# Reordered start of the adaLN block: split modulation weights, input loads moved to the sync queue, gate rows computed after the first score units, early Exp table load

A Trainium2 kernel in raw Bass, reviewed for correctness before it was run.

## The reference

~~~python
import numpy as np
import jax
import jax.numpy as jnp
def _softmax(x, axis=-1):
    return jax.nn.softmax(x, axis=axis)
def _gelu(x):
    return jax.nn.gelu(x, approximate=True)
def _silu(x):
    return jax.nn.silu(x)
def _sigmoid(x):
    return jax.nn.sigmoid(x)
def _layernorm(x, axis=-1, eps=1e-05):
    m = jnp.mean(x, axis=axis, keepdims=True)
    v = jnp.var(x, axis=axis, keepdims=True)
    return (x - m) / jnp.sqrt(v + eps)
def _scatter_add(tgt, idx, src, axis=0):
    return tgt.at[idx].add(src)
def _segment_sum(src, seg, n):
    return jax.ops.segment_sum(src, seg, n)
kernel_name = 'mk_adaln_d1_jaxref_r8_4f4051'
def setup_inputs(seed: int=0):
    np.random.seed(seed)
    _w = jnp.asarray
    def _L0_attn_setup():
        import jax, jax.numpy as jnp
        import numpy as np
        DIM = 256
        NUM_HEADS = 16
        HEAD_DIM = DIM // NUM_HEADS
        WINDOW_SIZE = 384
        SCALE = HEAD_DIM ** (-0.5)
        NEG_INF = -1000000000.0
        def _window_mask(q_len: int, kv_len: int) -> jnp.ndarray:
            i = jnp.arange(q_len)[:, None]
            j = jnp.arange(kv_len)[None, :]
            start = jnp.maximum(0, kv_len - WINDOW_SIZE + i)
            allowed = (j >= start) & (j <= i)
            return ~allowed
        key = jax.random.key(seed)
        ks = jax.random.split(key, 6)
        B, N = (2, 256)
        x = jax.random.normal(ks[0], (B, N, DIM), dtype=jnp.float32)
        w_init = 0.02
        Wq = jax.random.normal(ks[1], (DIM, DIM), dtype=jnp.float32) * w_init
        Wk = jax.random.normal(ks[2], (DIM, DIM), dtype=jnp.float32) * w_init
        Wv = jax.random.normal(ks[3], (DIM, DIM), dtype=jnp.float32) * w_init
        Wo = jax.random.normal(ks[4], (DIM, DIM), dtype=jnp.float32) * w_init
        zeros = jnp.zeros((DIM,), dtype=jnp.float32)
        return {'x': x, 'Wq': Wq, 'bq': zeros, 'Wk': Wk, 'bk': zeros, 'Wv': Wv, 'bv': zeros, 'Wo': Wo, 'bo': zeros}
    _L0_attn_in = _L0_attn_setup()
    def _L0_ffn_setup():
        import jax, jax.numpy as jnp
        import numpy as np
        E, TOPK, H, I, NSH = (8, 2, 256, 640, 2)
        B, S = (2, 128)
        key = jax.random.key(seed)
        ks = jax.random.split(key, 8)
        sc = 0.02
        return {'x': jax.random.normal(ks[0], (B, S, H), dtype=jnp.float32), 'w_router': jax.random.normal(ks[1], (E, H), dtype=jnp.float32), 'wg': jax.random.normal(ks[2], (E, I, H), dtype=jnp.float32) * sc, 'wu': jax.random.normal(ks[3], (E, I, H), dtype=jnp.float32) * sc, 'wd': jax.random.normal(ks[4], (E, H, I), dtype=jnp.float32) * sc, 'sg': jax.random.normal(ks[5], (NSH, I, H), dtype=jnp.float32) * sc, 'su': jax.random.normal(ks[6], (NSH, I, H), dtype=jnp.float32) * sc, 'sd': jax.random.normal(ks[7], (NSH, H, I), dtype=jnp.float32) * sc}
    _L0_ffn_in = _L0_ffn_setup()
    _L0_c = _w((lambda *s: np.random.randn(*s).astype(np.float32) * 0.05)(4, 256))
    _L0_wmod = _w((lambda *s: np.random.randn(*s).astype(np.float32) * 0.05)(256, 6 * 256) * 256 ** (-0.5))
    _d = {'L0_attn_x': _L0_attn_in['x'], 'L0_attn_Wq': _L0_attn_in['Wq'], 'L0_attn_bq': _L0_attn_in['bq'], 'L0_attn_Wk': _L0_attn_in['Wk'], 'L0_attn_bk': _L0_attn_in['bk'], 'L0_attn_Wv': _L0_attn_in['Wv'], 'L0_attn_bv': _L0_attn_in['bv'], 'L0_attn_Wo': _L0_attn_in['Wo'], 'L0_attn_bo': _L0_attn_in['bo'], 'L0_ffn_w_router': _L0_ffn_in['w_router'], 'L0_ffn_wg': _L0_ffn_in['wg'], 'L0_ffn_wu': _L0_ffn_in['wu'], 'L0_ffn_wd': _L0_ffn_in['wd'], 'L0_ffn_sg': _L0_ffn_in['sg'], 'L0_ffn_su': _L0_ffn_in['su'], 'L0_ffn_sd': _L0_ffn_in['sd'], 'L0_c': _L0_c, 'L0_wmod': _L0_wmod}
    _x0 = _d['L0_attn_x']
    _d['L0_attn_x'] = jax.random.normal(jax.random.fold_in(jax.random.key(seed), 1), (4, 256, 256), dtype=_x0.dtype)
    del _x0
    return _d
def reference(L0_attn_x, L0_attn_Wq, L0_attn_bq, L0_attn_Wk, L0_attn_bk, L0_attn_Wv, L0_attn_bv, L0_attn_Wo, L0_attn_bo, L0_ffn_w_router, L0_ffn_wg, L0_ffn_wu, L0_ffn_wd, L0_ffn_sg, L0_ffn_su, L0_ffn_sd, L0_c, L0_wmod):
    def _L0_attn_ref(x, Wq, bq, Wk, bk, Wv, bv, Wo, bo):
        import jax, jax.numpy as jnp
        import numpy as np
        DIM = 256
        NUM_HEADS = 16
        HEAD_DIM = DIM // NUM_HEADS
        WINDOW_SIZE = 384
        SCALE = HEAD_DIM ** (-0.5)
        NEG_INF = -1000000000.0
        def _window_mask(q_len: int, kv_len: int) -> jnp.ndarray:
            i = jnp.arange(q_len)[:, None]
            j = jnp.arange(kv_len)[None, :]
            start = jnp.maximum(0, kv_len - WINDOW_SIZE + i)
            allowed = (j >= start) & (j <= i)
            return ~allowed
        B, N, C = x.shape
        H, D = (NUM_HEADS, HEAD_DIM)
        q = (x @ Wq.T + bq).reshape(B, N, H, D).transpose(0, 2, 1, 3)
        k = (x @ Wk.T + bk).reshape(B, N, H, D).transpose(0, 2, 1, 3)
        v = (x @ Wv.T + bv).reshape(B, N, H, D).transpose(0, 2, 1, 3)
        scores = jnp.einsum('bhqd,bhkd->bhqk', q, k) * SCALE
        mask = _window_mask(N, N)
        scores = jnp.where(mask[None, None], NEG_INF, scores)
        attn = jax.nn.softmax(scores, axis=-1)
        out = jnp.einsum('bhqk,bhkd->bhqd', attn, v)
        out = out.transpose(0, 2, 1, 3).reshape(B, N, C)
        return out @ Wo.T + bo
    def _L0_ffn_ref(x, w_router, wg, wu, wd, sg, su, sd):
        import jax, jax.numpy as jnp
        import numpy as np
        E, TOPK, H, I, NSH = (8, 2, 256, 640, 2)
        B, S = (2, 128)
        b, s, h = x.shape
        xt = x.reshape(-1, h)
        T = xt.shape[0]
        logits = jnp.einsum('th,eh->te', xt.astype(jnp.float32), w_router.astype(jnp.float32))
        scores = jax.nn.sigmoid(logits)
        topk_w, topk_i = jax.lax.top_k(scores, TOPK)
        topk_w = topk_w / jnp.sum(topk_w, axis=-1, keepdims=True)
        comb = jnp.zeros((T, E), dtype=xt.dtype)
        comb = comb.at[jnp.arange(T)[:, None], topk_i].add(topk_w.astype(xt.dtype))
        gate = jax.nn.silu(jnp.einsum('th,eih->tei', xt, wg))
        up = jnp.einsum('th,eih->tei', xt, wu)
        expert_out = jnp.einsum('tei,ehi->teh', gate * up, wd)
        out = jnp.einsum('te,teh->th', comb, expert_out)
        sgate = jax.nn.silu(jnp.einsum('th,jih->tji', xt, sg))
        sup = jnp.einsum('th,jih->tji', xt, su)
        out = out + jnp.einsum('tji,jhi->th', sgate * sup, sd)
        return out.reshape(b, s, h)
    x = L0_attn_x
    mod = (_silu(L0_c) @ L0_wmod).reshape(L0_c.shape[0], 6, 1, -1)
    sa, ca, ga, sb, cb, gb = (mod[:, 0], mod[:, 1], mod[:, 2], mod[:, 3], mod[:, 4], mod[:, 5])
    ga = (2 * (ga >= 0) - 1) * jnp.maximum(jnp.abs(ga), 0.25)
    gb = (2 * (gb >= 0) - 1) * jnp.maximum(jnp.abs(gb), 0.25)
    h = _layernorm(x, axis=-1) * (1 + ca) + sa
    x = x + ga * _L0_attn_ref(h, L0_attn_Wq, L0_attn_bq, L0_attn_Wk, L0_attn_bk, L0_attn_Wv, L0_attn_bv, L0_attn_Wo, L0_attn_bo)
    h = _layernorm(x, axis=-1) * (1 + cb) + sb
    x = x + gb * _L0_ffn_ref(h, L0_ffn_w_router, L0_ffn_wg, L0_ffn_wu, L0_ffn_wd, L0_ffn_sg, L0_ffn_su, L0_ffn_sd)
    return x
_drawn_inputs = setup_inputs
def setup_inputs(seed=0):
    import zlib
    import numpy as np
    out = dict(_drawn_inputs(seed))
    spreads = {'L0_attn_bq': (0.0, 0.8),
     'L0_attn_bk': (0.0, 0.8),
     'L0_attn_bv': (0.0, 0.8),
     'L0_attn_bo': (0.0, 0.331)}
    factors = {'L0_attn_Wq': 8.0,
     'L0_attn_Wk': 8.0,
     'L0_attn_Wv': 8.0,
     'L0_attn_Wo': 6.371,
     'L0_ffn_w_router': 8.0,
     'L0_ffn_wg': 8.0,
     'L0_ffn_wu': 8.0,
     'L0_ffn_wd': 8.0,
     'L0_ffn_sg': 6.048,
     'L0_ffn_su': 5.98,
     'L0_ffn_sd': 5.981}
    for name, (base, spread) in spreads.items():
        noise = np.random.default_rng([zlib.crc32(name.encode()), seed]).standard_normal(out[name].shape)
        drawn = base * np.exp(spread * noise) if base else spread * noise
        out[name] = jnp.asarray(drawn.astype(out[name].dtype))
    for name, factor in factors.items():
        out[name] = (out[name] * factor).astype(out[name].dtype)
    return out
~~~

## The kernel before

This version passed the check below.

Parts that the change does not touch are left out, as marked.

~~~python
import concourse.bass as bass
from concourse import mybir
from contextlib import ExitStack
B, N, C = 4, 256, 256
H, D = 16, 16
P = 128
T = B * N
NT = T // P
TB = N // P
KC = C // P
GH = 4
G = H // GH
E, NSH, I = 8, 2, 640
IT = I // P
TC = 512
NCH = T // TC
SCALE = float(D) ** -0.5
NEG_INF = -1.0e9
EPS = 1e-5
SA, CA, GA, SB, CB, GB = range(6)
WC = 2 * KC * P + C
TOPK = 2
SW = 2 * P
STEPS = TOPK * T // SW + E - 1
LATE_FROM = 3
SHARED_AT = (E - 1, E - 3)
UN = 2 * B
HD = D + 1
VS = (H - 1) * HD + P
STR = P // GH
FLOOR = -3.0e38
EXP_MAX = 87.0
def adaln_block_kernel(nc, x, c_t, wmod, wqk, bqk, low_rows, wv, bv, wo, bo, wr, experts, shared, out):
# ... lines 34 to 37 left out
    ALU = mybir.AluOpType
    ACT = mybir.ActivationFunctionType
    AX = mybir.AxisListType
    ds = bass.ds
    x_tiles = x.rearrange("(n p) c -> p n c", p=P)
    out_tiles = out.rearrange("(n p) c -> p n c", p=P)
    ctx = ExitStack()
    with ctx:
        def sb(name, shape, dt=fp32, where=ctx):
            return where.enter_context(nc.sbuf_tensor(name, shape, dt))
        def sem(name):
            return ctx.enter_context(nc.semaphore(name))
        ident = sb("ident", [P, P])
        x_sb = sb("x_sb", [P, NT, C])
        gb_b = sb("gb_b", [P, B, C])
        stats = sb("stats", [P, NT, 6])
        mv = sb("mv", [P, NT, 2])
        var_eps = sb("var_eps", [P, NT])
        rstd = sb("rstd", [P, NT])
        half = sb("half", [P, TB])
        cand = sb("cand", [P, NT, E])
        thr = sb("thr", [P, E, T // SW])
        before = sb("before", [P, E, E])
        step_no = sb("step_no", [1, STEPS, E])
        upper = sb("upper", [P, P], bf16)
        ones = sb("ones", [P, P], bf16)
        wr_hi = sb("wr_hi", [P, KC, P], f32r)
        wr_lo = sb("wr_lo", [P, KC, P], f32r)
        xg = sb("xg", [P, TB, C])
        a5 = ExitStack()
        xt_hi, xt_lo = ([sb("xt_" + part, [P, KC, SW], f32r, where=a5)] for part in ("hi", "lo"))
        a5.close()
        lg_t = sb("lg_t", [E, T])
        rt = {n: sb("r_" + n, [P, NT, E]) for n in ("z", "e", "p", "s", "eq1", "t1", "m1", "s2", "eq2", "t2", "m2", "slot", "u1", "u2")}
        rv = {n: sb("r_" + n, [P, NT]) for n in ("v1", "i1", "v2", "i2", "den", "rden", "c1", "c2", "f1", "f2")}
        chosen = sb("chosen", [P, NT, E], bf16)
# ... lines 74 to 94 left out
        y_shared = sb("y_shared", [P, NT, C], where=a3)
        xt_hi.append(sb("xt_hi_odd", [P, KC, SW], f32r, where=a3))
        xt_lo.append(sb("xt_lo_odd", [P, KC, SW], f32r, where=a3))
        a3.close()
        h_hi = sb("h_hi", [P, KC, T], f32r)
        h_lo = sb("h_lo", [P, KC, T], f32r)
        a1 = ExitStack()
        bv_b = sb("bv_b", [P, C], where=a1)
        wqk_raw = sb("wqk_raw", [P, G, 2 * KC * P], where=a1)
        bqk_sb = sb("bqk_sb", [P, 3, G], where=a1)
        low_sb = sb("low_sb", [P, 1], where=a1)
        mask = sb("mask", [P, 3 * P], where=a1)
        zeros = sb("zeros", [P, C], where=a1)
        wqk_hi = sb("wqk_hi", [P, 2 * KC * P], f32r, where=a1)
        wqk_lo = sb("wqk_lo", [P, 2 * KC * P], f32r, where=a1)
        q_sub = sb("q_sub", [P, T], f32r, where=a1)
        q_st = sb("q_st", [P, T], f32r, where=a1)
        k_parts = sb("k_parts", [P, 2, T], f32r, where=a1)
        kd = sb("kd", [P, 2, GH, T], f32r, where=a1)
        SR, TR = 4, 2
        a0 = ExitStack()
        mod_sb = sb("mod_sb", [P, 2, KC, B], where=a0)
        wmod_sb = sb("wmod_sb", [P, KC, 6 * C], where=a0)
        ct_sb = sb("ct_sb", [P, KC, B], where=a0)
        sc_sb = sb("sc_sb", [P, KC, B], where=a0)
        wr_sb = sb("wr_sb", [P, KC, P], where=a0)
        wv_raw = sb("wv_raw", [P, KC, C], where=a0)
        wv_hi = sb("wv_hi", [P, KC, C], f32r, where=a0)
        wv_lo = sb("wv_lo", [P, KC, C], f32r, where=a0)
        rows = sb("rows", [B, 2, C], where=a0)
        gate_abs = sb("gate_abs", [B, 2, C], where=a0)
        gate_sign = sb("gate_sign", [B, 2, C], where=a0)
        a0.close()
        p_sb = sb("p_sb", [P, SR, 6 * P], where=a1)
        rmax = sb("rmax", [P, SR, 4], where=a1)
        nmax = sb("nmax", [P, SR, 4], where=a1)
        p_t = sb("p_t", [P, TR, 6 * P], where=a1)
        rsum = sb("rsum", [P, TR, 4], where=a1)
        late_from = nc.sbuf_bytes_remaining
        attn = sb("attn", [P, NT, C], where=a1)
        a8 = ExitStack()
        rows_fin = sb("rows_fin", [B, 4, C], where=a8)
        a8.close()
        h_mean = sb("h_mean", [P, 2, TB, C], where=a1)
        y_gated = sb("y_gated", [P, 2, TB, C], where=a1)
        a7 = ExitStack()
        ot_hi = sb("ot_hi", [P, 2, TB * C], f32r, where=a7)
        ot_lo = sb("ot_lo", [P, 2, TB * C], f32r, where=a7)
        a7.close()
        xn = sb("xn", [P, NT, C], where=a1)
        ga_b = sb("ga_b", [P, B, C], where=a1)
# ... lines 146 to 148 left out
        wo_lo = sb("wo_lo", [P, KC, C], f32r, where=a1)
        bo_b = sb("bo_b", [P, C], where=a1)
        v_from = nc.sbuf_bytes_remaining
        v_sb = sb("v_sb", [P, NT, VS], where=a1)
# ... lines 153 to 168 left out
        ps = ctx.enter_context(nc.psum_tensor("ps", [P, 8, 512], fp32))
# ... lines 170 to 276 left out
        UE = NCH * IT
        QB = (0, 2 * P)
        slots_x = nc.dram_tensor("slots_x", (STEPS * SW, C), fp32).ap()
        slots_y = nc.dram_tensor("slots_y", (STEPS * SW, C), fp32).ap()
        rows_dram = nc.dram_tensor("rows_dram", (B, 4, C), fp32).ap()
        block = ctx.enter_context(nc.Block())
        def load_expert(sp, e):
            sp.dma_start(w_raw[:, e, :, :], experts[e].rearrange("p (i w) -> p i w", w=WC)).then_inc(s_we[e], 16)
        def load_shared(sp, j):
            sp.dma_start(w_raw[:, SHARED_AT[j], :, :], shared[j].rearrange("p (i w) -> p i w", w=WC)).then_inc(s_ws[j], 16)
        def step_of(dram, k):
            return dram[ds(k * SW, SW), :].rearrange("(t p) c -> p t c", p=P)
        @block.sync
        def _(sp):
            def load_x(b):
                sp.dma_start(x_sb[:, TB * b:TB * b + TB, :], x_tiles[:, TB * b:TB * b + TB, :]).then_inc(s_xload[b], 16)
            sp.sem_inc(s_yst, 16)
            load_x(0)
            load_x(1)
            sp.dma_start(wqk_raw[:, 0, :], wqk[:, 0, :]).then_inc(s_wqkl[0], 16)
            load_x(2)
            load_x(3)
            sp.dma_start(wv_raw[:, :, :], wv).then_inc(s_wvl, 16)
            sp.dma_start(wqk_raw[:, 1:G, :], wqk[:, 1:G, :]).then_inc(s_wqkl[1], 16)
            sp.dma_start(wo_raw[:, :, :], wo).then_inc(s_wol, 16)
            sp.wait_ge(s_kdz, 2)
            def k_to_strips(g):
                for ch in range(NCH):
                    sp.wait_ge(s_k, g * NCH + ch + 1)
                    for r in range(GH):
                        rows_r, tok = slice(STR * r, STR * r + STR), slice(ch * TC, (ch + 1) * TC)
                        sp.dma_start(kd[rows_r, :, r, tok].bitcast(fp32), k_parts[rows_r, :, tok].bitcast(fp32)).then_inc(s_kd[ch], 16)
            slots_by_row = slots_x.rearrange("(p r) c -> p r c", p=P)
            third = STEPS * SW // P // (G - 1)
            sp.wait_ge(s_zeros, 1)
            with sp.Fori(0, G - 1) as g:
                k_to_strips(g)
                sp.dma_start(slots_by_row[:, ds(g * third, third), :],
                             zeros[:, :].unsqueeze(1).to_broadcast([P, third, C])).then_inc(s_zero, 16)
# ... lines 316 to 355 left out
        def inverse_deviation(pool, k):
            t = slice(TB * (k % B), TB * (k % B) + TB)
            pool.wait_ge(s_mv, TB * (k + 1))
            pool.tensor_scalar(var_eps[:, t], mv[:, t, 1], EPS, None, ALU.add).then_inc(s_pstep, 1)
            pool.wait_ge(s_pstep, 4 + k if k < B else 7 + k)
            pool.tensor_tensor(rstd[:, t], var_eps[:, t], half[:, :], ALU.pow).then_inc(s_rstd, 1)
        @block.gpsimd
        def _(pool):
            pool.memset(ident[:, :], 0.0).then_inc(s_pstep, 1)
            pool.memset(mask[:, :], 0.0).then_inc(s_pstep, 1)
            pool.memset(half[:, :], -0.5).then_inc(s_pstep, 1)
            pool.memset(zeros[:, :], 0.0).then_inc(s_zeros, 1)
            pool.wait_ge(s_pstep, 3)
# ... lines 369 to 382 left out
            pool.memset(ones[:, :], 1.0).then_inc(s_const, 1)
            pool.wait_ge(s_wrs, 1)
            pool.tensor_tensor(wr_lo[:, :, :], wr_sb[:, :, :], wr_hi[:, :, :].bitcast(fp32), ALU.subtract).then_inc(s_wrs, 1)
            pool.wait_ge(s_wos, 1)
            pool.tensor_tensor(wo_lo[:, :, :], wo_raw[:, :, :], wo_hi[:, :, :].bitcast(fp32), ALU.subtract).then_inc(s_wos, 1)
# ... lines 388 to 398 left out
            pool.affine_select(out=upper[:, :], in_=upper[:, :], compare_op=ALU.is_ge, fill=0.0,
                               base=-1, pattern=[[1, P]], channel_multiplier=-1).then_inc(s_const, 1)
            pool.wait_ge(s_gstep, 7)
            pool.dma_start(rows_dram, rows_fin[:, :, :]).then_inc(s_rows, 16)
            pool.wait_ge(s_rows, 16)
            for i, dst in enumerate((ga_b, gb_b, sb_b, cb_b)):
                pool.dma_start(dst[:, :, :], rows_dram[:, i, :].partition_broadcast(P)).then_inc(s_gb, 16)
            pool.wait_ge(s_gb, 16 * 4)
            pool.wait_ge(s_small, 16 * 5)
            pool.tensor_tensor(y_gated.rearrange("p a t c -> p (a t) c"), ga_b[:, :, :],
                               bo_b[:, :].unsqueeze(1).to_broadcast([P, B, C]), ALU.mult).then_inc(s_xb, 1)
            pool.wait_ge(s_xb, 1)
            pool.wait_ge(s_xn, NT)
            for b in range(B):
                pool.tensor_tensor(x_sb[:, TB * b:TB * b + TB, :], x_sb[:, TB * b:TB * b + TB, :],
                                   y_gated.rearrange("p a t c -> p (a t) c")[:, b:b + 1, :].to_broadcast([P, TB, C]),
                                   ALU.add).then_inc(s_xb, 1)
            for b in range(B):
                inverse_deviation(pool, B + b)
# ... lines 418 to 424 left out
            for n in range(NT):
                for j in range(TOPK):
                    pool.indirect_dma_start(slots_x[:, :], bass.IndirectOffsetOnAxis(ap=slot_i[j][:, n:n + 1], axis=0),
                                            h_tok[:, n, :], None).then_inc(s_scat, 16)
            pool.wait_ge(s_sh, 2)
            for n in range(NT):
                pool.tensor_tensor(y_shared[:, n, :], y_shared[:, n, :], gb_b[:, n // TB, :], ALU.mult).then_inc(s_shg, 1)
            for n in range(NT):
                pool.wait_ge(s_shg, n + 1)
                pool.tensor_tensor(x_sb[:, n, :], x_sb[:, n, :], y_shared[:, n, :], ALU.add).then_inc(s_x3, 1)
            pool.wait_ge(s_steps, 2)
            full_steps = pool.value_load(step_i[0:1, STEPS:STEPS + 1], min_val=1, max_val=STEPS)
# ... lines 437 to 450 left out
        def ln_norm(dve, k):
            dve.wait_ge(s_rstd, k + 1)
            for t in range(TB):
                n = TB * (k % B) + t
# ... lines 455 to 469 left out
        def ln_full(dve, k):
# ... lines 471 to 474 left out
            for c in range(KC):
                dve.tensor_scalar(h_full[:, k % 2, c, :], ps[:, 6 + k % 2, c * N:(c + 1) * N],
                                  mod_sb[:, 1, c, b:b + 1], mod_sb[:, 0, c, b:b + 1],
                                  ALU.mult, ALU.add).then_inc(s_hful, 1)
        def ln_low(dve, k):
            b = k % B
            dve.wait_ge(s_hhi, k + 1)
            dve.tensor_tensor(h_lo[:, :, b * N:(b + 1) * N], h_full[:, k % 2, :, :],
                              h_hi[:, :, b * N:(b + 1) * N].bitcast(fp32), ALU.subtract).then_inc(s_hlo, 1)
        def products(pe, dst, pairs, start=True, stop=True, skip=False):
            for j, (a, m) in enumerate(pairs):
                last = pe.matmul(dst, a, m, start=start and j == 0, stop=stop and j == len(pairs) - 1,
# ... lines 487 to 490 left out
        LG_AT, RK_AT = 3, 8
        OUT_CHANNELS, OUT_PROJECT = {3: 0, 5: 1}, {4: 0, 6: 1}
        OUT_BANKS = ((7, 7), (7, 7), (4, 6), (5, 7))
        def attention_to_channels(pe, b):
            pe.wait_ge(s_at, 1 + (G - 1) * UN + UN // B * (b + 1))
            if b == 0:
                pe.wait_ge(s_q, G * NCH)
            if b == 1:
                pe.wait_ge(s_yg, b)
# ... lines 500 to 530 left out
        LEAD = 3
        def split_tile(u):
            e, i = divmod(u - (IT + 2), UE)
            return (e + 1, i) if e >= 0 and i < (IT if e == 0 else LEAD) else None
        def next_weights(e, eid, i):
            if e == 1:
                return w_raw[:, SHARED_AT[1], i, :]
            return w_raw[:, ds(eid, 1), i, :].rearrange("p a w -> p (a w)")
        PROJ_K, PROJ_Q = {1: 0, 5: 1}, {2: 0, 6: 1}
        PROJ_BANK = 7
        FIRST_BANKS = ((5, 4), (7, 6))
        @block.tensor
        def _(pe):
            pe.wait_ge(s_sc, 1)
            pe.wait_ge(s_wmod[0], 16)
            for i, m in enumerate((SA, CA)):
                for c in range(KC):
                    col = m * C + c * P
                    o = (i * KC + c) * B
                    last = products(pe, ps[:, 0, o:o + B],
                                    [(wmod_sb[:, k, col:col + P], sc_sb[:, k, :]) for k in range(KC)])
            last.then_inc(s_modp, 1)
            pe.wait_ge(s_ident, 1)
            for b in range(B):
                ln_transpose(pe, b)
            def rows_by_batch():
                pe.wait_ge(s_wmod[1], 16)
                pe.wait_ge(s_mod, 2)
                for i, m in enumerate((GA, GB, SB, CB)):
                    last = products(pe, ps[0:B, i // 2, (i % 2) * C:(i % 2 + 1) * C],
                                    [(sc_sb[:, k, :], wmod_sb[:, k, m * C:(m + 1) * C]) for k in range(KC)])
                last.then_inc(s_modp, 1)
            def value_products(b):
                pe.wait_ge(s_hlo, b + 1)
                if b >= 2:
                    pe.wait_ge(s_v, b - 1)
                for t in range(TB):
                    tok = slice((TB * b + t) * P, (TB * b + t + 1) * P)
                    pairs = []
                    for k in range(KC):
                        pairs += three(h_hi[:, k, tok], h_lo[:, k, tok], wv_hi[:, k, :], wv_lo[:, k, :])
                    last = products(pe, ps[:, 2 + b % 2, t * C:(t + 1) * C], pairs)
                last.then_inc(s_vp, 1)
            def project(m, g, ch, bank, done):
                tok = slice(ch * TC, (ch + 1) * TC)
                pairs = []
                for k in range(KC):
                    w = slice((m * KC + k) * P, (m * KC + k + 1) * P)
                    pairs += three(wqk_hi[:, w], wqk_lo[:, w], h_hi[:, k, tok], h_lo[:, k, tok])
                products(pe, ps[:, bank, :], pairs).then_inc(done, 1)
            def project_k(g, ch, bank):
                pe.wait_ge(s_wqks, g + 1)
                pe.wait_ge(s_q, g * NCH + ch)
                project(1, g, ch, bank, s_projk)
            def project_q(g, ch, bank):
                pe.wait_ge(s_k, g * NCH + ch + 1)
                project(0, g, ch, bank, s_projq)
            def scores(g, u):
                b, pair = u // 2, u % 2
                if u % (UN // NCH) == 0:
                    ch = u // (UN // NCH)
                    pe.wait_ge(s_q, g * NCH + ch + 1)
                    pe.wait_ge(s_kd[ch], (g + 1) * GH * 16)
                if not (isinstance(g, int) and g * UN + u < 2):
# ... lines 595 to 635 left out
                    if u in OUT_PROJECT and last:
                        project_out(pe, OUT_PROJECT[u])
                    if u in PROJ_K and not last:
                        project_k(g + 1, PROJ_K[u], PROJ_BANK)
                    if u in PROJ_Q and not last:
                        project_q(g + 1, PROJ_Q[u], PROJ_BANK)
            pe.wait_ge(s_wqks, 1)
            for ch in range(NCH):
                pe.wait_ge(s_hlo, (ch + 1) * TC // N)
                project(1, 0, ch, FIRST_BANKS[ch][0], s_projk)
                project(0, 0, ch, FIRST_BANKS[ch][1], s_projq)
                if ch == 0:
                    pe.wait_ge(s_wvs, 2)
                for b in range(ch * TC // N, (ch + 1) * TC // N):
                    value_products(b)
            rows_by_batch()
            pe.wait_ge(s_gstep, 3)
            for u in range(3):
                scores(0, u)
                if u == 0:
                    pe.wait_ge(s_v, B)
            transposes(0, 0)
            with pe.Fori(0, G - 1) as g:
                group(g)
            pe.wait_ge(s_wos, 2)
            group(G - 1, last=True)
            pe.wait_ge(s_at, 1 + G * UN)
            for b in range(2, B):
                attention_to_channels(pe, b)
            project_out(pe, 2)
            tokens_to_channels(pe, 0)
            project_out(pe, 3)
            tokens_to_channels(pe, 1)
            tokens_to_channels(pe, 2)
            def router(ch):
                pe.wait_ge(s_h2l, (ch + 1) * TC // N)
                tok = slice(ch * TC, (ch + 1) * TC)
                pairs = []
                for k in range(KC):
                    pairs += three(wr_hi[:, k, :], wr_lo[:, k, :], h_hi[:, k, tok], h_lo[:, k, tok])
                products(pe, ps[:, 4 + ch, :], pairs).then_inc(s_lg, 1)
            pe.wait_ge(s_wrs, 2)
            router(0)
            tokens_to_channels(pe, 3)
# ... lines 680 to 772 left out
            for i in range(LEAD):
                if i == 1:
                    down(NSH * UE - 1)
                step_gate_up(0, i, 0)
            pe.wait_ge(s_sh, 2)
            with pe.Fori(0, STEPS // 2) as pair:
                for odd in range(2):
                    k = pair * 2 + odd
                    step_tokens(k + 1, 7)
                    step_products(k, odd)
            step_products(STEPS - 1, 0, last=True)
        @block.scalar
        def _(act):
            act.sem_inc(s_yo, 2)
            act.dma_start(ct_sb[:, :, :], c_t).then_inc(s_ct, 16)
            act.dma_start(wmod_sb[:, :, 0:2 * C], wmod[:, :, 0:2 * C]).then_inc(s_wmod[0], 16)
            act.dma_start(bqk_sb[:, :, :], bqk).then_inc(s_small, 16)
            act.dma_start(low_sb[:, :], low_rows).then_inc(s_small, 16)
            act.dma_start(bv_b[:, :], bv.partition_broadcast(P)).then_inc(s_small, 16)
            act.dma_start(bo_b[:, :], bo.partition_broadcast(P)).then_inc(s_small, 16)
            act.dma_start(wmod_sb[:, :, 2 * C:6 * C], wmod[:, :, 2 * C:6 * C]).then_inc(s_wmod[1], 16)
            act.dma_start(wr_sb[:, :, :], wr).then_inc(s_small, 16)
            act.wait_ge(s_ct, 16)
            act.activation(sc_sb[:, :, :], ct_sb[:, :, :], ACT.Silu).then_inc(s_sc, 1)
            act.wait_ge(s_wqkl[0], 16)
            act.activation(wqk_hi[:, :], wqk_raw[:, 0, :], ACT.Copy).then_inc(s_wqkh, 1)
            for b in range(B):
                if b == 2:
                    act.wait_ge(s_wvl, 16)
                    act.activation(wv_hi[:, :, :], wv_raw[:, :, :], ACT.Copy).then_inc(s_wvs, 1)
                ln_high(act, b)
            def group_weights_high(g):
                act.wait_ge(s_projq, g * NCH)
                act.sem_inc(s_own, 1)
                act.activation(wqk_hi[:, :], wqk_raw[:, ds(g, 1), :].rearrange("p a w -> p (a w)"),
                               ACT.Copy).then_inc(s_wqkh, 1)
            def k_high(g, ch, bank, first=False):
                tok = slice(ch * TC, (ch + 1) * TC)
                act.wait_ge(s_projk, g * NCH + ch + 1)
                if not first:
                    act.wait_ge(s_kd[ch], g * GH * 16)
                act.sem_inc(s_own, 1)
                act.activation(k_parts[:, 0, tok], ps[:, bank, :], ACT.Identity, bias=bqk_sb[:, 2, ds(g, 1)]).then_inc(s_khi, 1)
            def q_high(g, ch, bank, first=False):
                tok = slice(ch * TC, (ch + 1) * TC)
                act.wait_ge(s_projq, g * NCH + ch + 1)
                if not first:
                    act.wait_ge(s_q, g * NCH + ch + 1 - NCH)
                act.sem_inc(s_own, 1)
                act.activation(q_sub[:, tok], ps[:, bank, :], ACT.Identity,
                               scale=low_sb[:, 0:1], bias=bqk_sb[:, 1, ds(g, 1)]).then_inc(s_qsub, 1)
            def exps(g, u):
                act.wait_ge(s_nm, g * UN + u + 1)
# ... lines 826 to 831 left out
                last.then_inc(s_exp, 1)
            def weights_out(g, u):
                act.wait_ge(s_t, g * UN + u + 1)
                act.activation(p_t[:, u % TR, 0:3 * P], ps[:, 4, 0:3 * P], ACT.Copy).then_inc(s_pta, 1)
            def group(g, last=False):
                for u in range(UN):
# ... lines 838 to 848 left out
                    if not (last and over):
                        weights_out(g + over, ahead)
                    if u in OUT_CHANNELS and last:
                        attention_high(OUT_CHANNELS[u])
            def attention_high(b):
                act.wait_ge(s_ot, b + 1)
                if b >= 2:
                    act.wait_ge(s_y, b - 1)
                act.activation(ot_hi[:, b % 2, :], ps[:, OUT_BANKS[b][0], :], ACT.Copy).then_inc(s_oth, 1)
            act.wait_ge(s_small, 16 * 5)
            for ch in range(NCH):
                k_high(0, ch, FIRST_BANKS[ch][0], first=True)
                q_high(0, ch, FIRST_BANKS[ch][1], first=True)
            act.activation(wr_hi[:, :, :], wr_sb[:, :, :], ACT.Copy).then_inc(s_wrs, 1)
            act.wait_ge(s_wol, 16)
            act.activation(wo_hi[:, :, :], wo_raw[:, :, :], ACT.Copy).then_inc(s_wos, 1)
            act.wait_ge(s_wqkl[1], 16)
            act.wait_ge(s_wrs, 2)
            exps(0, 0)
            weights_out(0, 0)
            exps(0, 1)
            with act.Fori(0, G - 1) as g:
                group(g)
            group(G - 1, last=True)
            for b in range(2, B):
                attention_high(b)
            def shared_high(i):
                act.activation(w_hi[:, i, :], w_raw[:, SHARED_AT[0], i, :], ACT.Copy).then_inc(s_wh, 1)
            act.wait_ge(s_ws[0], 16)
            for b in range(B):
                shared_high(b)
                channels_high(act, b)
            for i in range(B, IT):
# ... lines 882 to 886 left out
            for u in range(NSH * UE):
                if u == LG_AT:
                    act.wait_ge(s_rz, 1)
                    act.activation(rt["e"][:, :, :], rt["z"][:, :, :], ACT.Exp).then_inc(s_re, 1)
                act.wait_ge(s_gu, u + 1)
                if u >= 2:
# ... lines 893 to 911 left out
                if u == 0:
                    act.wait_ge(s_lg, NCH)
                    act.activation(lg_t[:, :], ps[0:E, 4:6, :].rearrange("p a w -> p (a w)"), ACT.Copy).then_inc(s_lgt, 1)
            act.wait_ge(s_dn, NSH * UE)
# ... lines 916 to 950 left out
        def _(dve):
            dve.sem_inc(s_at, 1)
            steps = {}
            def step(ins, s):
                steps[s.name] = steps.get(s.name, 0) + 1
                ins.then_inc(s, 1)
                dve.wait_ge(s, steps[s.name])
            def modulation():
                dve.wait_ge(s_modp, 1)
                half_cols = KC * B
                flat = mod_sb[:, :, :, :].rearrange("p a c b -> p (a c b)")
                dve.tensor_copy(flat[:, 0:half_cols], ps[:, 0, 0:half_cols]).then_inc(s_mod, 1)
                dve.tensor_scalar(flat[:, half_cols:2 * half_cols], ps[:, 0, half_cols:2 * half_cols], 1.0, None,
                                  ALU.add).then_inc(s_mod, 1)
                dve.wait_ge(s_mod, 2)
            def rows_out():
                dve.wait_ge(s_modp, 2)
                dve.tensor_copy(rows[:, 0:2, :], ps[0:B, 0, :].rearrange("b (i c) -> b i c", c=C)).then_inc(s_gstep, 1)
                dve.tensor_copy(rows_fin[:, 2, :], ps[0:B, 1, 0:C]).then_inc(s_gstep, 1)
                dve.tensor_scalar(rows_fin[:, 3, :], ps[0:B, 1, C:2 * C], 1.0, None, ALU.add).then_inc(s_gstep, 1)
            def gates():
                dve.wait_ge(s_gstep, 3)
                dve.scalar_tensor_tensor(out=gate_abs[:, :, :], in0=rows[:, 0:2, :], scalar=-1.0, in1=rows[:, 0:2, :],
                                         op0=ALU.mult, op1=ALU.max).then_inc(s_gstep, 1)
                dve.tensor_scalar(gate_sign[:, :, :], rows[:, 0:2, :], 0.0, 2.0, ALU.is_ge, ALU.mult).then_inc(s_gstep, 1)
                dve.wait_ge(s_gstep, 5)
                dve.tensor_scalar(gate_sign[:, :, :], gate_sign[:, :, :], 1.0, None, ALU.subtract).then_inc(s_gstep, 1)
                dve.wait_ge(s_gstep, 6)
                dve.scalar_tensor_tensor(out=rows_fin[:, 0:2, :], in0=gate_abs[:, :, :], scalar=0.25, in1=gate_sign[:, :, :],
                                         op0=ALU.max, op1=ALU.mult).then_inc(s_gstep, 1)
                dve.wait_ge(s_gstep, 7)
            for b in range(B):
                dve.wait_ge(s_xload[b], 16)
                ln_stats(dve, b)
                if b >= 1:
                    ln_norm(dve, b - 1)
                if b == 1:
                    modulation()
                if b == 2:
                    dve.wait_ge(s_wqkh, 1)
                    dve.tensor_tensor(wqk_lo[:, :], wqk_raw[:, 0, :], wqk_hi[:, :].bitcast(fp32), ALU.subtract).then_inc(s_wqks, 1)
                    ln_full(dve, 0)
            ln_full(dve, 1)
            ln_low(dve, 0)
            ln_norm(dve, B - 1)
            ln_low(dve, 1)
            ln_full(dve, 2)
            dve.wait_ge(s_wvs, 1)
            dve.tensor_tensor(wv_lo[:, :, :], wv_raw[:, :, :], wv_hi[:, :, :].bitcast(fp32), ALU.subtract).then_inc(s_wvs, 1)
            ln_full(dve, 3)
            ln_low(dve, 2)
            ln_low(dve, 3)
            def group_weights_low(g):
                dve.wait_ge(s_wqkh, g + 1)
                dve.tensor_tensor(wqk_lo[:, :], wqk_raw[:, ds(g, 1), :].rearrange("p a w -> p (a w)"),
                                  wqk_hi[:, :].bitcast(fp32), ALU.subtract).then_inc(s_wqks, 1)
            def k_low(g, ch, bank):
                tok = slice(ch * TC, (ch + 1) * TC)
                dve.wait_ge(s_khi, g * NCH + ch + 1)
                dve.scalar_tensor_tensor(out=k_parts[:, 1, tok], in0=ps[:, bank, :], scalar=bqk_sb[:, 2, ds(g, 1)],
                                         in1=k_parts[:, 0, tok].bitcast(fp32), op0=ALU.add, op1=ALU.subtract).then_inc(s_k, 1)
            def q_strips(g, ch, bank):
                tok = slice(ch * TC, (ch + 1) * TC)
                dve.wait_ge(s_qsub, g * NCH + ch + 1)
                dve.scalar_tensor_tensor(out=q_st[:, tok], in0=ps[:, bank, :], scalar=bqk_sb[:, 0, ds(g, 1)],
                                         in1=q_sub[:, tok].bitcast(fp32), op0=ALU.add, op1=ALU.subtract).then_inc(s_q, 1)
            def masked(g, u):
                pair = u % 2
# ... lines 1019 to 1029 left out
                dve.wait_ge(s_ttr, g * UN + u + 1)
                dve.tensor_scalar(nmax[:, u % SR, :], rmax[:, u % SR, :], -SCALE, None, ALU.mult).then_inc(s_nm, 1)
            def weights_out(g, u):
                dve.wait_ge(s_t, g * UN + u + 1)
                dve.tensor_copy(p_t[:, u % TR, 3 * P:6 * P], ps[:, 5, 0:3 * P]).then_inc(s_ptv, 1)
# ... lines 1035 to 1056 left out
            def residual(b):
                dve.wait_ge(s_yg, b + 1)
                tiles = slice(TB * b, TB * b + TB)
                dve.tensor_tensor(x_sb[:, tiles, :], x_sb[:, tiles, :], y_gated[:, b % 2, :, :], ALU.add).then_inc(s_x2, 1)
                dve.wait_ge(s_x2, b + 1)
                ln_stats(dve, B + b)
            def modulated(b):
                dve.wait_ge(s_mv, TB * (B + b + 1))
                for t in range(TB):
                    n = TB * b + t
                    dve.scalar_tensor_tensor(out=h_mean[:, b % 2, t, :], in0=x_sb[:, n, :], scalar=mv[:, n, 0:1],
                                             in1=cb_b[:, b, :], op0=ALU.subtract, op1=ALU.mult).then_inc(s_hstep, 1)
                dve.wait_ge(s_rstd, B + b + 1)
                for t in range(TB):
                    n = TB * b + t
                    dve.wait_ge(s_hstep, n + 1)
                    dve.scalar_tensor_tensor(out=h_tok[:, n, :], in0=h_mean[:, b % 2, t, :], scalar=rstd[:, n:n + 1],
                                             in1=sb_b[:, b, :], op0=ALU.mult, op1=ALU.add).then_inc(s_htok, 1)
            def group(g, last=False):
                for u in range(UN):
# ... lines 1077 to 1097 left out
            def values_out(b):
                dve.wait_ge(s_vp, b + 1)
                for t in range(TB):
                    last = dve.tensor_tensor(v_sb[:, TB * b + t, 0:H * HD].rearrange("p (h d) -> p h d", d=HD)[:, :, 0:D],
                                             ps[:, 2 + b % 2, t * C:(t + 1) * C].rearrange("p (h d) -> p h d", d=D),
                                             bv_b[:, :].rearrange("p (h d) -> p h d", d=D), ALU.add)
                last.then_inc(s_v, 1)
            for ch in range(NCH):
                if ch == 0:
                    dve.wait_ge(s_small, 16 * 5)
                k_low(0, ch, FIRST_BANKS[ch][0])
                q_strips(0, ch, FIRST_BANKS[ch][1])
                if ch == 0:
                    dve.wait_ge(s_const, 4)
                for b in range(ch * TC // N, (ch + 1) * TC // N):
                    values_out(b)
            rows_out()
            for u in range(3):
                masked(0, u)
            gates()
            dve.wait_ge(s_wrs, 2)
            weights_out(0, 0)
            with dve.Fori(0, G - 1) as g:
                group(g)
            group(G - 1, last=True)
            attention_low(2)
            modulated(0)
            attention_low(3)
            gated(2)
            residual(2)
            modulated(1)
            gated(3)
            channels_low(dve, 0)
            residual(3)
            modulated(2)
            channels_low(dve, 1)
            modulated(3)
            channels_low(dve, 2)
            channels_low(dve, 3)
            R = s_rstep
            wide = lambda v: v.unsqueeze(2).to_broadcast([P, NT, E])
            def sigmoid():
                dve.wait_ge(s_re, 1)
                step(dve.tensor_scalar(rt["p"][:, :, :], rt["e"][:, :, :], 1.0, None, ALU.add), R)
                step(dve.reciprocal(rt["s"][:, :, :], rt["p"][:, :, :]), R)
            def largest(src, j):
# ... lines 1144 to 1148 left out
            def second():
                step(dve.scalar_tensor_tensor(out=rt["s2"][:, :, :], in0=rt["m1"][:, :, :], scalar=-2.0,
                                              in1=rt["s"][:, :, :], op0=ALU.mult, op1=ALU.add), R)
                largest(rt["s2"], "2")
                dve.tensor_tensor(chosen[:, :, :], rt["m1"][:, :, :], rt["m2"][:, :, :], ALU.add).then_inc(s_rk_in, 1)
            def weights():
                step(dve.tensor_tensor(rv["den"][:, :], rv["v1"][:, :], rv["v2"][:, :], ALU.add), R)
# ... lines 1156 to 1255 left out
            for k in range(B + 2):
                if k < B:
                    for n in range(TB * k, TB * k + TB):
                        dve.wait_ge(s_c1, n + 1)
                        dve.scalar_tensor_tensor(out=mix[:, n, :], in0=y_in[:, n, 1, :], scalar=rv["c2"][:, n:n + 1],
                                                 in1=y_in[:, n, 0, :], op0=ALU.mult, op1=ALU.add).then_inc(s_c2, 1)
                if 0 <= k - 1 < B:
                    tiles = slice(TB * (k - 1), TB * k)
# ... lines 1264 to 1266 left out
                if 0 <= k - 2:
                    tiles = slice(TB * (k - 2), TB * (k - 1))
                    dve.wait_ge(s_c3, k - 1)
                    dve.tensor_tensor(x_sb[:, tiles, :], x_sb[:, tiles, :], mix[:, tiles, :], ALU.add).then_inc(s_res, 1)
def kernel(**inputs):
    import numpy as np
# ... lines 1273 to 1283 left out
    low = np.tile(np.repeat(np.array([0.0, 1.0], np.float32), D), GH)
# ... lines 1285 to 1305 left out
    args = [nc.dram_tensor(k, v.shape, mybir.dt.from_np(v.dtype), kind="ExternalInput").ap() for k, v in arrays.items()]
    out = nc.dram_tensor("out_x", (T, C), mybir.dt.float32, kind="ExternalOutput").ap()
# ... lines 1308 to 1311 left out
~~~

## The change

The change shortens the path to the first attention scores. The modulation weights are split in two, and the less urgent small loads move to the sync queue behind the activations. The per-batch gate and shift rows are then computed in PSUM banks 6 and 7 after the second score unit, instead of holding banks 0 and 1 in front of the first. The start-up buffers are re-packed so that each softmax slot covers only data already finished with when the slot is first written, and a tiny Exp pulls the table load ahead of the first softmax.

~~~diff
--- before.py
+++ after.py
@@ -54,8 +54,9 @@
         mv = sb("mv", [P, NT, 2])
         var_eps = sb("var_eps", [P, NT])
         rstd = sb("rstd", [P, NT])
         half = sb("half", [P, TB])
+        exp_half = sb("exp_half", [P, TB])
         cand = sb("cand", [P, NT, E])
         thr = sb("thr", [P, E, T // SW])
         before = sb("before", [P, E, E])
         step_no = sb("step_no", [1, STEPS, E])
@@ -111,24 +112,25 @@
         q_st = sb("q_st", [P, T], f32r, where=a1)
         k_parts = sb("k_parts", [P, 2, T], f32r, where=a1)
         kd = sb("kd", [P, 2, GH, T], f32r, where=a1)
         SR, TR = 4, 2
+        rmax = sb("rmax", [P, SR, 4], where=a1)
+        nmax = sb("nmax", [P, SR, 4], where=a1)
         a0 = ExitStack()
-        mod_sb = sb("mod_sb", [P, 2, KC, B], where=a0)
-        wmod_sb = sb("wmod_sb", [P, KC, 6 * C], where=a0)
-        ct_sb = sb("ct_sb", [P, KC, B], where=a0)
-        sc_sb = sb("sc_sb", [P, KC, B], where=a0)
         wr_sb = sb("wr_sb", [P, KC, P], where=a0)
         wv_raw = sb("wv_raw", [P, KC, C], where=a0)
         wv_hi = sb("wv_hi", [P, KC, C], f32r, where=a0)
         wv_lo = sb("wv_lo", [P, KC, C], f32r, where=a0)
+        wmod_sb = [sb("wmod_first", [P, KC, 2 * C], where=a0)]
+        mod_sb = sb("mod_sb", [P, 2, KC, B], where=a0)
+        ct_sb = sb("ct_sb", [P, KC, B], where=a0)
+        sc_sb = sb("sc_sb", [P, KC, B], where=a0)
+        wmod_sb.append(sb("wmod_rest", [P, KC, 4 * C], where=a0))
         rows = sb("rows", [B, 2, C], where=a0)
         gate_abs = sb("gate_abs", [B, 2, C], where=a0)
         gate_sign = sb("gate_sign", [B, 2, C], where=a0)
         a0.close()
         p_sb = sb("p_sb", [P, SR, 6 * P], where=a1)
-        rmax = sb("rmax", [P, SR, 4], where=a1)
-        nmax = sb("nmax", [P, SR, 4], where=a1)
         p_t = sb("p_t", [P, TR, 6 * P], where=a1)
         rsum = sb("rsum", [P, TR, 4], where=a1)
         late_from = nc.sbuf_bytes_remaining
         attn = sb("attn", [P, NT, C], where=a1)
@@ -295,9 +297,15 @@
             load_x(1)
             sp.dma_start(wqk_raw[:, 0, :], wqk[:, 0, :]).then_inc(s_wqkl[0], 16)
             load_x(2)
             load_x(3)
+            sp.dma_start(bqk_sb[:, :, :], bqk).then_inc(s_small, 16)
+            sp.dma_start(low_sb[:, :], low_rows).then_inc(s_small, 16)
             sp.dma_start(wv_raw[:, :, :], wv).then_inc(s_wvl, 16)
+            sp.dma_start(bv_b[:, :], bv.partition_broadcast(P)).then_inc(s_small, 16)
+            sp.dma_start(bo_b[:, :], bo.partition_broadcast(P)).then_inc(s_small, 16)
+            sp.dma_start(wr_sb[:, :, :], wr).then_inc(s_small, 16)
+            sp.dma_start(wmod_sb[1][:, :, :], wmod[:, :, 2 * C:6 * C]).then_inc(s_wmod[1], 16)
             sp.dma_start(wqk_raw[:, 1:G, :], wqk[:, 1:G, :]).then_inc(s_wqkl[1], 16)
             sp.dma_start(wo_raw[:, :, :], wo).then_inc(s_wol, 16)
             sp.wait_ge(s_kdz, 2)
             def k_to_strips(g):
@@ -547,19 +555,20 @@
                 for c in range(KC):
                     col = m * C + c * P
                     o = (i * KC + c) * B
                     last = products(pe, ps[:, 0, o:o + B],
-                                    [(wmod_sb[:, k, col:col + P], sc_sb[:, k, :]) for k in range(KC)])
+                                    [(wmod_sb[0][:, k, col:col + P], sc_sb[:, k, :]) for k in range(KC)])
             last.then_inc(s_modp, 1)
             pe.wait_ge(s_ident, 1)
             for b in range(B):
                 ln_transpose(pe, b)
             def rows_by_batch():
                 pe.wait_ge(s_wmod[1], 16)
-                pe.wait_ge(s_mod, 2)
+                pe.wait_ge(s_q, NCH)
                 for i, m in enumerate((GA, GB, SB, CB)):
-                    last = products(pe, ps[0:B, i // 2, (i % 2) * C:(i % 2 + 1) * C],
-                                    [(sc_sb[:, k, :], wmod_sb[:, k, m * C:(m + 1) * C]) for k in range(KC)])
+                    cols = slice((m - GA) * C, (m - GA + 1) * C)
+                    last = products(pe, ps[0:B, 6 + i // 2, (i % 2) * C:(i % 2 + 1) * C],
+                                    [(sc_sb[:, k, :], wmod_sb[1][:, k, cols]) for k in range(KC)])
                 last.then_inc(s_modp, 1)
             def value_products(b):
                 pe.wait_ge(s_hlo, b + 1)
                 if b >= 2:
@@ -647,15 +656,16 @@
                 if ch == 0:
                     pe.wait_ge(s_wvs, 2)
                 for b in range(ch * TC // N, (ch + 1) * TC // N):
                     value_products(b)
-            rows_by_batch()
-            pe.wait_ge(s_gstep, 3)
             for u in range(3):
                 scores(0, u)
                 if u == 0:
                     pe.wait_ge(s_v, B)
+                if u == 1:
+                    rows_by_batch()
             transposes(0, 0)
+            pe.wait_ge(s_gstep, 3)
             with pe.Fori(0, G - 1) as g:
                 group(g)
             pe.wait_ge(s_wos, 2)
             group(G - 1, last=True)
@@ -784,15 +794,9 @@
         @block.scalar
         def _(act):
             act.sem_inc(s_yo, 2)
             act.dma_start(ct_sb[:, :, :], c_t).then_inc(s_ct, 16)
-            act.dma_start(wmod_sb[:, :, 0:2 * C], wmod[:, :, 0:2 * C]).then_inc(s_wmod[0], 16)
-            act.dma_start(bqk_sb[:, :, :], bqk).then_inc(s_small, 16)
-            act.dma_start(low_sb[:, :], low_rows).then_inc(s_small, 16)
-            act.dma_start(bv_b[:, :], bv.partition_broadcast(P)).then_inc(s_small, 16)
-            act.dma_start(bo_b[:, :], bo.partition_broadcast(P)).then_inc(s_small, 16)
-            act.dma_start(wmod_sb[:, :, 2 * C:6 * C], wmod[:, :, 2 * C:6 * C]).then_inc(s_wmod[1], 16)
-            act.dma_start(wr_sb[:, :, :], wr).then_inc(s_small, 16)
+            act.dma_start(wmod_sb[0][:, :, :], wmod[:, :, 0:2 * C]).then_inc(s_wmod[0], 16)
             act.wait_ge(s_ct, 16)
             act.activation(sc_sb[:, :, :], ct_sb[:, :, :], ACT.Silu).then_inc(s_sc, 1)
             act.wait_ge(s_wqkl[0], 16)
             act.activation(wqk_hi[:, :], wqk_raw[:, 0, :], ACT.Copy).then_inc(s_wqkh, 1)
@@ -862,9 +866,10 @@
             act.activation(wr_hi[:, :, :], wr_sb[:, :, :], ACT.Copy).then_inc(s_wrs, 1)
             act.wait_ge(s_wol, 16)
             act.activation(wo_hi[:, :, :], wo_raw[:, :, :], ACT.Copy).then_inc(s_wos, 1)
             act.wait_ge(s_wqkl[1], 16)
-            act.wait_ge(s_wrs, 2)
+            act.wait_ge(s_rstd, 1)
+            act.activation(exp_half[:, :], half[:, :], ACT.Exp).then_inc(s_own, 1)
             exps(0, 0)
             weights_out(0, 0)
             exps(0, 1)
             with act.Fori(0, G - 1) as g:
@@ -964,11 +969,11 @@
                                   ALU.add).then_inc(s_mod, 1)
                 dve.wait_ge(s_mod, 2)
             def rows_out():
                 dve.wait_ge(s_modp, 2)
-                dve.tensor_copy(rows[:, 0:2, :], ps[0:B, 0, :].rearrange("b (i c) -> b i c", c=C)).then_inc(s_gstep, 1)
-                dve.tensor_copy(rows_fin[:, 2, :], ps[0:B, 1, 0:C]).then_inc(s_gstep, 1)
-                dve.tensor_scalar(rows_fin[:, 3, :], ps[0:B, 1, C:2 * C], 1.0, None, ALU.add).then_inc(s_gstep, 1)
+                dve.tensor_copy(rows[:, 0:2, :], ps[0:B, 6, :].rearrange("b (i c) -> b i c", c=C)).then_inc(s_gstep, 1)
+                dve.tensor_copy(rows_fin[:, 2, :], ps[0:B, 7, 0:C]).then_inc(s_gstep, 1)
+                dve.tensor_scalar(rows_fin[:, 3, :], ps[0:B, 7, C:2 * C], 1.0, None, ALU.add).then_inc(s_gstep, 1)
             def gates():
                 dve.wait_ge(s_gstep, 3)
                 dve.scalar_tensor_tensor(out=gate_abs[:, :, :], in0=rows[:, 0:2, :], scalar=-1.0, in1=rows[:, 0:2, :],
                                          op0=ALU.mult, op1=ALU.max).then_inc(s_gstep, 1)
@@ -983,11 +988,10 @@
                 dve.wait_ge(s_xload[b], 16)
                 ln_stats(dve, b)
                 if b >= 1:
                     ln_norm(dve, b - 1)
-                if b == 1:
+                if b == 2:
                     modulation()
-                if b == 2:
                     dve.wait_ge(s_wqkh, 1)
                     dve.tensor_tensor(wqk_lo[:, :], wqk_raw[:, 0, :], wqk_hi[:, :].bitcast(fp32), ALU.subtract).then_inc(s_wqks, 1)
                     ln_full(dve, 0)
             ln_full(dve, 1)
@@ -1110,14 +1114,15 @@
                 if ch == 0:
                     dve.wait_ge(s_const, 4)
                 for b in range(ch * TC // N, (ch + 1) * TC // N):
                     values_out(b)
-            rows_out()
+            dve.wait_ge(s_wrs, 2)
             for u in range(3):
                 masked(0, u)
+                if u == 1:
+                    rows_out()
+            weights_out(0, 0)
             gates()
-            dve.wait_ge(s_wrs, 2)
-            weights_out(0, 0)
             with dve.Fori(0, G - 1) as g:
                 group(g)
             group(G - 1, last=True)
             attention_low(2)
~~~

## The check

The check is the build for the chip, then a run in the instruction-level simulator with its race detector on. The run must end, and the outputs must be finite and agree with the reference within bounds. The ways it can end:

A. it passes
B. a data race: two accesses to the same memory (SBUF, PSUM or DRAM) that nothing orders, a PSUM bank conflict among them
C. a semaphore race: a wait that different increments can meet, or an increment or clear that is not ordered with a wait and can change what the wait sees
D. deadlock or hang: instructions wait on each other for ever, whether the build finds the cycle, the simulator stops, or the run times out
E. NaN or inf turns up in an output or on the way
F. wrong values: finite, but they differ from the reference by more than the check allows
G. a read of memory that was never written or still holds another tile's data, or an access out of bounds
H. the build refuses the kernel: no space, an operand or instruction that the hardware rules do not allow, or a check of the builder such as low-precision accumulation
I. the chip stops the program with an error

## The review, before the run

**SBUF overlay (a0 under p_sb, p_t, rsum, attn).** Byte offsets from the start of a0:
- wr_sb 0, wv_raw 1024, wv_hi 3072, wv_lo 5120, wmod_first 7168
- mod_sb 11264, ct_sb 11328, sc_sb 11360, wmod_rest 11392
- rows 19584, gate_abs 21632, gate_sign 23680, end 25728

p_sb takes 0–12288 in slots of 3072, p_t 12288–18432, rsum up to 18464, and attn runs to 26656.

- Slot 0 covers wr_sb and wv_raw. The vector engine now has `dve.wait_ge(s_wrs, 2)` before `masked(0, 0)`. wv_raw's readers are closed through s_wvs and s_vp. The scalar engine dropped its own s_wrs wait, but `exps` waits on s_nm, which follows the vector wait.
- Slot 1 and the head of slot 2 cover wv_hi and wv_lo. `values_out(3)` waits s_vp 4, so the value products are over.
- The rest of slot 2 is wmod_first, whose reads end at s_modp 1, already awaited in `modulation()`.
- Slot 3 covers the last 2048 bytes of wmod_first, mod_sb, ct_sb, sc_sb and the first 896 bytes of wmod_rest. It is first written by unit 3 inside `group`, after `rows_out` waited s_modp 2.
- p_t slot 0 covers wmod_rest. The scalar half waits s_t 1, from transposes that PE issues after `rows_by_batch`. The vector half follows `rows_out`.
- rmax and nmax had to leave their old place, since `masked(0, 0)` now runs before wmod_rest is read. They sit ahead of a0, on fresh bytes.
- attn covers rows and the gate buffers. `gates()` ends with `dve.wait_ge(s_gstep, 7)` before `group`. The s_at protocol points to the vector engine as attn's writer, though that line is not shown.

The sizes before `late_from` sum to the same total, so p_t, attn and everything after them keep their distance from the start of a1. rmax and nmax now sit just below p_sb. Their last use precedes the last transposes that free p_sb.

**PSUM.** `rows_by_batch` now writes banks 6 and 7, last used by the chunk 1 projections (`FIRST_BANKS` entry (7, 6)). `pe.wait_ge(s_q, NCH)` is met only after `q_strips(0, 1)`. That instruction follows `k_low` on the same engine, and both follow the scalar reads. The next writers are the group's outputs and `PROJ_BANK` 7, behind `pe.wait_ge(s_gstep, 3)`. Only scores(0, 2) and the transposes run in between, and they use banks 0, 1 and 4, 5.

Bank 0 lost its explicit `s_mod` wait. scores(0, 0) waits s_q 1, which comes after `dve.wait_ge(s_mod, 2)` in vector order, so modulation's reads are closed. Banks 2 and 3 still have `pe.wait_ge(s_v, B)`.

**Indices.** wmod_rest holds columns 2C to 6C, so `(m - GA) * C` gives 0, 3C, C, 2C for GA, GB, SB, CB. Bank 6 holds GA and GB, and bank 7 holds SB and CB, as `rows_out` reads them.

**Semaphore counts.** s_small still receives five loads and is awaited at 80. s_modp reaches 1 then 2, and s_gstep reaches 3 then 7. The moved loads stand before the sync engine's first wait.

**Deadlock.** PE runs scores 0, s_v, scores 1, rows, scores 2, transposes, then s_gstep. The vector engine runs masked 0, masked 1, rows_out, masked 2, weights_out, gates. Each wait is met by work already issued on the other side. `modulation()` moved to b == 2 still precedes `ln_full(dve, 0)` and needs only s_modp 1.

**Early Exp.** `half` is written by a pool memset behind s_pstep. `act.wait_ge(s_rstd, 1)` follows the pool's first power, so the read is ordered and initialised. exp_half is never read.

**Least trust.** The extra increment of `s_own` comes first: no wait on it is visible, and it looks like a counter that only carries waits, but a hidden wait would see one more. Next come the few bytes exp_half adds to a large layout, and the hidden `late_from` checks.

Numerics are unchanged.

Chances: A 86%, B 5%, C 2%, D 2%, E 0.5%, F 1%, G 1%, H 2%, I 0.5%.

Forecast: A

## The result

The version passed the check.

## An earlier try

An earlier version of this change read memory that it had not written, or went out of bounds:

~~~text
RuntimeError: Attempt to read data for sbuf tensor wmod_rest (id: 96) accessed memory that's potentially conflicting with
  - rmax (line 47, 
~~~

From that version to this one:

~~~diff
--- before.py
+++ after.py
@@ -107,35 +107,35 @@
         mask = sb("mask", [P, 3 * P], where=a1)
         zeros = sb("zeros", [P, C], where=a1)
         wqk_hi = sb("wqk_hi", [P, 2 * KC * P], f32r, where=a1)
         wqk_lo = sb("wqk_lo", [P, 2 * KC * P], f32r, where=a1)
         q_sub = sb("q_sub", [P, T], f32r, where=a1)
         q_st = sb("q_st", [P, T], f32r, where=a1)
         k_parts = sb("k_parts", [P, 2, T], f32r, where=a1)
         kd = sb("kd", [P, 2, GH, T], f32r, where=a1)
         SR, TR = 4, 2
+        rmax = sb("rmax", [P, SR, 4], where=a1)
+        nmax = sb("nmax", [P, SR, 4], where=a1)
         a0 = ExitStack()
         wr_sb = sb("wr_sb", [P, KC, P], where=a0)
         wv_raw = sb("wv_raw", [P, KC, C], where=a0)
         wv_hi = sb("wv_hi", [P, KC, C], f32r, where=a0)
         wv_lo = sb("wv_lo", [P, KC, C], f32r, where=a0)
         wmod_sb = [sb("wmod_first", [P, KC, 2 * C], where=a0)]
         mod_sb = sb("mod_sb", [P, 2, KC, B], where=a0)
         ct_sb = sb("ct_sb", [P, KC, B], where=a0)
         sc_sb = sb("sc_sb", [P, KC, B], where=a0)
         wmod_sb.append(sb("wmod_rest", [P, KC, 4 * C], where=a0))
         rows = sb("rows", [B, 2, C], where=a0)
         gate_abs = sb("gate_abs", [B, 2, C], where=a0)
         gate_sign = sb("gate_sign", [B, 2, C], where=a0)
         a0.close()
         p_sb = sb("p_sb", [P, SR, 6 * P], where=a1)
-        rmax = sb("rmax", [P, SR, 4], where=a1)
-        nmax = sb("nmax", [P, SR, 4], where=a1)
         p_t = sb("p_t", [P, TR, 6 * P], where=a1)
         rsum = sb("rsum", [P, TR, 4], where=a1)
         late_from = nc.sbuf_bytes_remaining
         attn = sb("attn", [P, NT, C], where=a1)
         a8 = ExitStack()
         rows_fin = sb("rows_fin", [B, 4, C], where=a8)
         a8.close()
         h_mean = sb("h_mean", [P, 2, TB, C], where=a1)
         y_gated = sb("y_gated", [P, 2, TB, C], where=a1)
~~~

## Which parts matter

Each of these was run through the same check:

- the change without its part at lines 968 to 1119 (from `dve.tensor_copy(rows[:, 0:2, :], ps[0:B, 0, :].rearrange("b (i c) -> b`) of the kernel before: read memory that it had not written, or went out of bounds ("RuntimeError: Attempt to read data for psum tensor ps (id: 1) accessed memory that's partially uninitialized")

## Why

The riskiest part is the start-up overlay: `a0` is closed before `p_sb`, `p_t`, `rsum` and `attn` are declared, so those later tensors reuse its bytes. Counted from the start of `a0`, with the printed sizes laid end to end, `wmod_rest` is 11392 to 19584. `p_sb` is 0 to 12288 and `p_t` is 12288 to 18432.

**rmax and nmax.** An earlier try decides this one. There both were still declared between `p_sb` and `p_t`, so `rmax` began at 12288, inside `wmod_rest`. The new order runs `masked(0, 0)` before the read of `wmod_rest` in `rows_by_batch`, and the simulator stopped on that read, naming `rmax`.

In the kernel before, `rmax` overlapped the last 64 bytes of `wmod_sb` by the same arithmetic. It was harmless there, because `rows_by_batch()` and `pe.wait_ge(s_gstep, 3)` stood ahead of the first scores. The final version declares the two tensors ahead of `a0`, off the overlay. That shifts `a0` by their 128 bytes and leaves `p_t` at the same distance from the start of `a1`.

**p_sb slots.** Slot 0 (0 to 3072) covers `wr_sb` and `wv_raw`. The pool engine's subtraction for `wr_lo` is the last shown reader of `wr_sb`, and `dve.wait_ge(s_wrs, 2)` now stands before `masked(0, u)`. Left in its old place behind `gates()`, it would not order that subtraction before the first write of slot 0 (not run).

Slot 3 reaches the first 896 bytes of `wmod_rest`. Unit 3 is the first to use that slot, inside `group`, after `rows_out` has passed `dve.wait_ge(s_modp, 2)`.

**p_t and attn.** The scalar engine's half of `p_t` waits on `s_t`, which follows transposes that PE issues after `rows_by_batch`. The vector engine's half follows `rows_out`. `attn` covers `rows`, `gate_abs` and `gate_sign`, and `gates()` ends on `dve.wait_ge(s_gstep, 7)` before `group`.

**PSUM banks.** The gate rows moved from banks 0 and 1 to 6 and 7, because scores now run first. The run with the vector-engine part left out decides that producer and consumer must move together. There `rows_out` still read banks 0 and 1 while PE wrote 6 and 7, and the simulator refused a partly uninitialised `ps` read. That run kept the old vector order as well, so it does not test the moved `s_wrs` wait by itself.

Banks 6 and 7 last held the second chunk's projections, whose last reader is `q_strips(0, 1, …)`. `pe.wait_ge(s_q, NCH)` waits for exactly that. The old `s_mod` wait could go, since scores at unit 0 wait for `s_q`, and `q_strips` comes after `dve.wait_ge(s_mod, 2)` in vector order. In each bank the two row groups follow one another, so the second start finds the first sum complete. The next shown users of bank 7 are held by `pe.wait_ge(s_gstep, 3)`.

**Indices and counts.** `(m - GA) * C` gives 0, 3C, C and 2C for GA, GB, SB and CB, matching columns 2C to 6C. `s_small` still receives five loads, against waits for 80.

**No cycle.** PE reaches the rows product after scores 1. The vector engine reaches `rows_out` after `masked(0, 1)`, which needs only scores already issued. PE's `s_gstep` wait is met by `rows_out`, and `gates()` does not hold it.

**Not settled.** The bodies of `scores`, `masked` and `exps` are partly left out, so their banks and targets are inferred, and so is the engine that writes `attn`. No run isolates the small Exp, the moved loads or the moved `modulation()` call.

## On a chip

The pass does not show whether the reordering saves time, or whether the small Exp really brings the table load forward; the Trainium skill's "ScalarE: Activation LUTs" prices a switch of table set at about 2.7 µs, but nothing shown measures this kernel. Running on a chip also rests on the orderings holding there, since the skill's "PSUM — Partial Sum Buffer" says that two engines in one bank and quadrant at once raise a collision error; the waits in the code argue against that, and no chip run is shown.

## The review in hindsight

The forecast was right. The deciding step was laying out the overlay in bytes and asking, for each later tensor, whether its first write comes after the last read beneath it. The sentence "rmax and nmax had to leave their old place, since `masked(0, 0)` now runs before wmod_rest is read" describes the fault on which the earlier try stopped. The review also paired `rows_by_batch` and `rows_out` on banks 6 and 7, the pairing that the run with a part left out broke.

At least two statements went beyond the printed code: that "Their last use precedes the last transposes that free p_sb", and the banks given for scores(0, 2). Both concern lines left out, and the pass does not contradict them. Least trust went to the extra `s_own` increment, while the runs put the danger in the overlay and the bank move, both of which the review had closed.

## What to carry to other kernels

When work is moved later in a kernel with overlaid buffers, list every tensor that reuses its inputs' bytes and compare the first write of each with the new last read. Small statistics tensors count too: 64 bytes of `rmax` were enough to break the earlier try. When a result moves to another PSUM bank, move its reader in the same change, make the writer wait for all of the bank's previous readers, on every engine, and check that the bank's next writer waits for the new reader.
